# A change to a kernel

A Trainium2 kernel in raw Bass. Each change is traced through the code before it is run; then its result is given, and at the end why.

## The inputs

From the reference program:

~~~python
kernel_name = 'mk_recurrent_d2_jaxref_r8_fd8f37'
~~~

The reference program's inputs, by name, type and shape:

~~~text
L0_attn_x: float32 [4, 512, 512]
L0_attn_wq: float32 [512, 512]
L0_attn_wk: float32 [512, 128]
L0_attn_wv: float32 [512, 128]
L0_attn_wo: float32 [512, 512]
L0_ffn_W_gate: float32 [512, 8]
L0_ffn_b_gate: float32 [8]
L0_ffn_W_e: float32 [8, 512, 512]
L0_ffn_b_e: float32 [8, 512]
L1_attn_Lambda_ri: float32 [64, 2]
L1_attn_p_ri: float32 [64, 2]
L1_attn_q_ri: float32 [64, 2]
L1_attn_Vc_ri: float32 [64, 64, 2]
L1_attn_Ct_ri: float32 [1, 64, 2]
L1_attn_Bp: float32 [64, 1]
L1_attn_D: float32 [1]
L1_attn_log_step: float32 [1]
L1_ffn_weight: float32 [512, 512]
L1_ffn_weight_scale_inv: float32 [4, 4]
L1_ffn_bias: float32 [512]
~~~

## The kernel

This version passes the check below. Parts that the changes do not touch are left out, as marked.

~~~python
from contextlib import ExitStack
import numpy as np
import concourse.bass as bass
from concourse import mybir
from concourse.alu_op_type import AluOpType as ALU
ACT = mybir.ActivationFunctionType
AX = mybir.AxisListType
F32 = mybir.dt.float32
BF16 = mybir.dt.bfloat16
U32 = mybir.dt.uint32
F32R = mybir.dt.float32r
I32 = mybir.dt.int32
P = 128
NB, S, D = 4, 512, 512
# ... lines 15 to 19 left out
E, TOPK = 8, 2
NS = 64
MT = NT * TOPK + E - 1
# ... lines 23 to 26 left out
KVG = 2 * KV * HD + E
# ... lines 28 to 45 left out
    work, at = {}, 0
# ... lines 47 to 53 left out
UNITS, WORK = schedule()
# ... lines 55 to 60 left out
    first, last, at = times_of(0), times_of(KB - 1), {}
# ... lines 62 to 70 left out
for _name, _n in (("ident", P), ("mask", S), ("tri", P), ("cos", TPB * 8), ("sin", TPB * 8), ("s4", 16),
                  ("lower", E * E), ("i128", NT), ("i128m", MT + 1), ("tile", MT), ("iota", P), ("tilenum", TOPK * NT), ("part", 1), ("half", 1), ("eps", 1), ("minus", 1), ("sel", E), ("quarter", 1)):
# ... lines 73 to 75 left out
def constants():
# ... lines 77 to 90 left out
    put("lower", (np.arange(E)[None, :] < np.arange(E)[:, None]).reshape(1, -1))
# ... lines 92 to 96 left out
    put("part", p)
# ... lines 98 to 101 left out
    put("sel", np.arange(E)[None, :] == p[:, None] % 32)
# ... lines 103 to 105 left out
def due(n):
    return not isinstance(n, int) or n > 0
def nth(b, u):
    return b * (TPB // 2) + u // 2 + 1
def alone(e):
    e.nop(nofuse=True)
# ... lines 112 to 133 left out
def build(nc, x_d, wq_d, wk_d, wv_d, wo_d, wg_d, bg_d, we_d, be_d, lam_d, p_d, q_d, vct_d, ct_d, bp_d, dd_d,
          step_d, wft_d, sc_d, bf_d, const_d, dft_d, out_d):
    ctx = ExitStack()
    with ctx:
# ... lines 138 to 162 left out
        w_e = sb("w_e", [P, E, KB, D])
# ... lines 164 to 181 left out
        be3 = sb("be3", [P, D], BF16)
        sel_e = sb("sel_e", [P, E, P], BF16)
# ... lines 184 to 207 left out
        def parts(name, shape, space, word):
# ... lines 209 to 223 left out
        a_add = sems("a_add", 2)
# ... lines 225 to 229 left out
        qk_parts = parts("qk_parts", [P, 2, 2, NQK, 2 * P], "s_tok", 2 * NQK * P)
        qt_first = parts("qt_first", [P, HALF, S], "s_tok", 2 * NQK * P + 2 * 2 * NQK * 2 * P)
# ... lines 232 to 234 left out
        xh = parts("xh", [P, 2, KB, P], "arena", used[0])
        take([P, 2, KB, P])
        proj_high, proj_low = (parts(name, [P, KB * (D + KVG)], space, word)
                               for name, space, word in (("proj_high", "w_e", (E - E // NB) * KB * D), ("proj_low", "w_proj", 0)))
        assert D + KVG <= E // NB * D
        cut = KB * D
        wq_parts, wkvg_parts = ([w[:, span].rearrange("p (k n) -> p k n", k=KB) for w in (proj_high, proj_low)]
                                for span in (slice(0, cut), slice(cut, None)))
# ... lines 243 to 247 left out
        bgb = take([P, E])
        logit = take([P, NT, E])
        e_load = sem("e_load")
        be_load = sem("be_load")
# ... lines 252 to 256 left out
        above, equal = take([P, TPB, E, E]), take([P, TPB, E, E])
        rank = take([P, TPB, E])
# ... lines 259 to 270 left out
        xl = parts("xl", [P, 2, KB, P], "arena", RB_AT - 2 * D)
        picks = take([P, TOPK, NT, E], restart=RB_AT)
        first, second = picks[:, 0], picks[:, 1]
        take([P, 3, NT, E])
        pos = take([P, NT, E])
        chosen_b = take([P, NT, E], BF16)
        tiles_of, end_a, end_b = (take([P, E]) for _ in range(3))
# ... lines 278 to 282 left out
        compared = arena[:, RB_AT + 2 * NT * E:RB_AT + 2 * NT * E + MT * E]
# ... lines 284 to 293 left out
        ahead_of, count_of = bank[4][:, 0:P], bank[4][:, P:P + E]
# ... lines 295 to 304 left out
        def sp_a(e):
# ... lines 306 to 315 left out
            for part in range(3):
                e.dma_start(be_f[32 * part:32 * part + E, :], be_d).then_inc(be_load, 16)
# ... lines 318 to 333 left out
        def dve_a(e, st):
            v = nc.vector
            e.wait_ge(a_load, 32)
            def prepare(b, u):
# ... lines 338 to 340 left out
                if (b, u) == (0, 1):
# ... lines 342 to 344 left out
                    v.memset(be3[:, :], 0.0).then_inc(dve_steps, st.one())
# ... lines 346 to 348 left out
                if (b, u) == (0, 2):
                    v.tensor_copy(sel_e[:, :, :], const("sel").unsqueeze(2).to_broadcast([P, E, P])).then_inc(dve_steps, st.one())
            def ranks(b, piece):
                shape = [P, TPB, E, E]
# ... lines 353 to 360 left out
                if piece == 1:
                    e.wait_ge(dve_steps, st.count())
                    lower = const("lower").rearrange("p (e j) -> p e j", e=E).unsqueeze(1).to_broadcast(shape)
# ... lines 364 to 379 left out
            def moments(b, u):
                e.wait_ge(dve_steps, st.count())
                alone(e)
                v.bn_aggr(mv[:, u, :], stats[:, u, 0:6]).then_inc(a_stat[u % 2], 1)
            def split(w, parts_of_w, before):
                for k in range(KB):
                    e.wait_ge(a_high, before + k + 1)
                    v.tensor_tensor(parts_of_w[1][:, k, :], w[:, k, :], parts_of_w[0][:, k, :].bitcast(F32), ALU.subtract)\
                        .then_inc(a_low, 1)
            def low(b, u):
# ... lines 390 to 392 left out
                v.tensor_tensor(xl[:, u % 2].rearrange("p k t -> p (k t)"), turned_x(b, u)[:, :],
                                xh[:, u % 2].rearrange("p k t -> p (k t)").bitcast(F32), ALU.subtract).then_inc(a_xl[u % 2], 1)
            def rope(b, u, between=()):
                if due(at := 4 * (nth(b, u) - 1)):
                    e.wait_ge(a_add[u % 2], at)
# ... lines 398 to 403 left out
                        v.tensor_tensor(o4, x4, tab.to_broadcast([P, heads, 2, 8]), ALU.mult).then_inc(dve_steps, st.one())
                    if name == "q":
                        for n in between:
                            maxima(e, 0, 0, n)
                if isinstance(b, int) and (b, u) == (0, 3):
                    e.wait_ge(s4_b, 1)
                    v.tensor_copy(right_b[:, 0], bank[5][:, 3 * P:3 * P + 2 * NS].rearrange("p (n c) -> p n c", c=2)).then_inc(s4_be, 1)
                    e.wait_ge(s4_be, 1)
                e.wait_ge(dve_steps, st.count())
                v.tensor_tensor(logit[:, b * TPB + u, :], ps_kvg[u % 2][:, 2 * KV * HD:KVG], bgb, ALU.add)\
                    .then_inc(a_rope[u % 2], 1)
            def turned_low(b, u):
                e.wait_ge(a_qh, b * TPB + u + 1)
                high, low = (qk_parts[:, u // 2, c, :, (u % 2) * P:(u % 2 + 1) * P] for c in (0, 1))
                v.tensor_tensor(low, qk_turned, high.bitcast(F32), ALU.subtract).then_inc(a_ql, 1)
            def ahead(b, u, more, n, stage):
                if u + n < TPB or more:
                    stage(b + (u + n) // TPB, (u + n) % TPB)
            def sequence(b, more):
                for u in range(TPB):
                    if u == 3:
                        turned_low(b, 0)
                    elif due(b):
                        turned_low(b - 1, u + 1)
                    ahead(b, u, more, 3, statistics)
                    first = () if more else AHEAD[u]
                    for n in first[:1]:
                        maxima(e, 0, 0, n)
                    if first == AHEAD[-1]:
                        maxima_parts(e, st, 0, 0)
                        maxima_rows(e, 0, 0)
                    ahead(b, u, more, 1, low)
                    ahead(b, u, more, 3, moments)
                    rope(b, u, first[1:2])
                    for n in first[2:]:
                        maxima(e, 0, 0, n)
                    if isinstance(b, int):
                        prepare(b, u)
                    if due(b):
                        ranks(b - 1, u)
            for u in range(2):
                statistics(0, u)
                moments(0, u)
            split(wq, wq_parts, 0)
            low(0, 0)
            split(wkvg, wkvg_parts, KB)
            statistics(0, 2)
            moments(0, 2)
            st.close()
            sequence(0, True)
            st.close()
            with e.Fori(1, NB - 1) as b:
                st.enter(b, TPB * (1 + 4) + 7)
                sequence(b, True)
            st.leave(1, NB - 1)
            sequence(NB - 1, False)
            for piece in range(TPB):
                ranks(NB - 1, piece)
            for n in (0, 1):
                maxima(e, 0, 1, n)
            turned_low(NB - 1, 1)
            dve_slots(e, st)
# ... lines 466 to 474 stand in the diff
            dve_rows(e, st)
            for n in range(6, NJ):
                maxima(e, 0, 1, n)
            maxima_parts(e, st, 0, 1)
            maxima_rows(e, 0, 1)
            dve_experts(e, st)
            for n in (0, 1):
                maxima(e, 0, 2, n)
            e.wait_ge(r_chosen, NB)
            st.close()
        def act_s4_loads(e):
            for dst, src in ((lam_b, lam_d), (left_b[:, 0], ct_d.rearrange("o n c -> (o n) c")), (left_b[:, 1], q_d), (right_b[:, 1], p_d)):
                e.dma_start(dst, src.partition_broadcast(P)).then_inc(s4_load, 16)
            e.dma_start(vct[0:NS], vct_d).then_inc(s4_load, 16)
            e.dma_start(bp_c[0:NS], bp_d).then_inc(s4_load, 16)
            e.dma_start(log_step, step_d.partition_broadcast(P)).then_inc(s4_load, 16)
            e.dma_start(d_c, dd_d.partition_broadcast(P)).then_inc(s4_load, 16)
        def numerators(e, st, c):
            v = nc.vector
            e.wait_ge(s4_be, 1)
            shape = [P, 2, 2, NS]
            lr, li = (left_b[:, :, :, i].unsqueeze(2).to_broadcast(shape) for i in (0, 1))
            rr, ri = (right_b[:, :, :, i].unsqueeze(1).to_broadcast(shape) for i in (0, 1))
            v.tensor_tensor(num[:, c], lr, rr if c == 0 else ri, ALU.mult).then_inc(dve_steps, st.one())
            v.tensor_tensor(num_t, li, ri if c == 0 else rr, ALU.mult).then_inc(dve_steps, st.one())
            e.wait_ge(dve_steps, st.count())
            v.tensor_tensor(num[:, c], num[:, c], num_t, ALU.add if c == 0 else ALU.subtract).then_inc(dve_steps, st.one())
            e.wait_ge(dve_steps, st.count())
        def dve_s4(e, st, b, h):
            v = nc.vector
            if not (isinstance(b, int) and b == NB - 1):
                h -= 2
            def tt(out, a, b, op):
                v.tensor_tensor(out, a, b, op).then_inc(dve_steps, st.one())
                e.wait_ge(dve_steps, st.count())
            tab = const("s4").rearrange("p (c k) -> p c k", c=4)
            if h == 0:
                if isinstance(b, int) and b == 0:
                    e.wait_ge(s4_step, 1)
                v.tensor_copy(col[:, 0:4], tab[:, :, bass.ds(b, 1)]).then_inc(dve_steps, st.one())
                e.wait_ge(dve_steps, st.count())
                v.tensor_scalar(col[:, 4:6], col[:, 2:4], -1.0, None, ALU.mult).then_inc(dve_steps, st.one())
                v.tensor_scalar(col[:, 0:2], col[:, 0:2], inv_step, None, ALU.mult).then_inc(dve_steps, st.one())
                e.wait_ge(dve_steps, st.count())
                lam_r, lam_i = lam_b[:, :, 0], lam_b[:, :, 1]
                v.tensor_scalar(den_r, lam_r, col[:, 4:5], col[:, 0:1], ALU.mult, ALU.add).then_inc(dve_steps, st.one())
                v.tensor_scalar(den_a, lam_i, col[:, 3:4], None, ALU.mult).then_inc(dve_steps, st.one())
                v.tensor_scalar(den_i, lam_r, col[:, 5:6], col[:, 1:2], ALU.mult, ALU.add).then_inc(dve_steps, st.one())
                v.tensor_scalar(den_b, lam_i, col[:, 4:5], None, ALU.mult).then_inc(dve_steps, st.one())
                e.wait_ge(dve_steps, st.count())
                tt(den_r, den_r, den_a, ALU.add)
                tt(den_i, den_i, den_b, ALU.add)
            if h == 1:
                tt(den_a, den_r, den_r, ALU.mult)
                tt(den_b, den_i, den_i, ALU.mult)
                tt(den_a, den_a, den_b, ALU.add)
                v.reciprocal(den_a, den_a).then_inc(dve_steps, st.one())
                e.wait_ge(dve_steps, st.count())
                tt(den_r, den_r, den_a, ALU.mult)
                tt(den_i, den_i, den_a, ALU.mult)
            shape = [P, 4, NS]
            n_r, n_i = (num[:, c].rearrange("p l r n -> p (l r) n") for c in (0, 1))
            d_r, d_i = (d.unsqueeze(1).to_broadcast(shape) for d in (den_r, den_i))
            for c, x, y, op in ((0, n_r, n_i, ALU.add), (1, n_i, n_r, ALU.subtract)):
# ... lines 539 to 543 left out
                    v.tensor_reduce(part_sum[:, c], big[2], AX.X, ALU.add).then_inc(dve_steps, st.one())
                    e.wait_ge(dve_steps, st.count())
            if h == 5:
                v.tensor_copy(sums[:, :, bass.ds(b, 1), :], part_sum.unsqueeze(2)).then_inc(dve_steps, st.one())
                e.wait_ge(dve_steps, st.count())
            if h < 6 or not (isinstance(b, int) and b == NB - 1):
                return
            if h == 7:
                return
            shape = [P, KB, 2]
            h_r, h_i = (tab[:, c].unsqueeze(2).to_broadcast(shape) for c in (2, 3))
            s_r, s_i = sums[:, 0, :, 2:4], sums[:, 1, :, 2:4]
            tt(hx[:, 0], h_r, s_r, ALU.mult)
            tt(hx[:, 1], h_i, s_i, ALU.mult)
            tt(hx[:, 0], hx[:, 0], hx[:, 1], ALU.subtract)
            tt(hx[:, 1], h_r, s_i, ALU.mult)
            tt(hx[:, 2], h_i, s_r, ALU.mult)
            tt(hx[:, 1], hx[:, 1], hx[:, 2], ALU.add)
            y_r, y_i, x_r, x_i = hx[:, 0, :, 0], hx[:, 1, :, 0], hx[:, 0, :, 1], hx[:, 1, :, 1]
            v.tensor_scalar(x_r, x_r, 1.0, None, ALU.add).then_inc(dve_steps, st.one())
            e.wait_ge(dve_steps, st.count())
            tt(sq, x_r, x_r, ALU.mult)
            tt(w_r, x_i, x_i, ALU.mult)
            tt(sq, sq, w_r, ALU.add)
            v.reciprocal(sq, sq).then_inc(dve_steps, st.one())
            e.wait_ge(dve_steps, st.count())
            t0, t1 = hx[:, 3, :, 0], hx[:, 4, :, 0]
            for w, a, b, op in ((w_r, y_r, y_i, ALU.add), (w_i, y_i, y_r, ALU.subtract)):
                tt(t0, a, x_r, ALU.mult)
                tt(t1, b, x_i, ALU.mult)
                tt(w, t0, t1, op)
                tt(w, w, sq, ALU.mult)
            a_r, a_i = sums[:, 0, :, 1], sums[:, 1, :, 1]
            for c, x, y, op in ((0, w_r, w_i, ALU.subtract), (1, w_i, w_r, ALU.add)):
                tt(t0, a_r, x, ALU.mult)
                tt(t1, a_i, y, ALU.mult)
                tt(t0, t0, t1, op)
                tt(roots[:, c], sums[:, c, :, 0], t0, ALU.subtract)
            e.nop().then_inc(s4_roots, 1)
        def dve_taps(e, st):
            v = nc.vector
            e.wait_ge(s4_taps, 1)
            v.memset(taps[:, 0:P], 0.0).then_inc(dve_steps, st.one())
            v.tensor_copy(taps[:, P:P + D], bank[5]).then_inc(dve_steps, st.one())
            e.wait_ge(dve_steps, st.count())
            v.tensor_tensor(taps[:, P:P + 1], taps[:, P:P + 1], d_c, ALU.add).then_inc(s4_row, 1)
        def pe_s4(e):
            t = nc.tensor
            e.wait_ge(s4_bw, 1)
            t.matmul(bank[5][:, 3 * P:3 * P + 2 * NS], bp_w[0:NS, :], vct[0:NS].rearrange("p n c -> p (n c)"), start=True, stop=True).then_inc(s4_b, 1)
        def pe_taps(e, c):
            t = nc.tensor
            if c == 0:
                e.wait_ge(s4_roots, 1)
                e.wait_ge(c_dft, 32)
                e.wait_ge(b_m, NB * NG * NJ)
            for k in range(KB):
                i = t.matmul(bank[5], roots[:, c, k:k + 1].to_broadcast([P, P]), dft[c][:, k, :],
                             start=(c + k == 0), stop=(c + k == KB))
            if c == 1:
                i.then_inc(s4_taps, 1)
        def sp_taps(e):
            e.wait_ge(s4_row, 1)
# ... lines 607 to 612 stand in the diff
            def inverse_root(b, u):
                e.wait_ge(a_stat[u % 2], nth(b, u))
                g.tensor_tensor(rstd[:, u, :], mv[:, u, 1:2], const("eps"), ALU.add).then_inc(pool_steps, st.one())
                g.tensor_tensor(shift[:, u, :], mv[:, u, 0:1], const("minus"), ALU.mult).then_inc(pool_steps, st.one())
                e.wait_ge(pool_steps, st.count())
                g.tensor_tensor(rstd[:, u, :], rstd[:, u, :], const("half"), ALU.pow).then_inc(pool_steps, st.one())
                e.wait_ge(pool_steps, st.count())
                g.tensor_tensor(shift[:, u, :], shift[:, u, :], rstd[:, u, :], ALU.mult).then_inc(a_rstd[u % 2], 1)
            def constant_columns():
                e.wait_ge(a_rstd[0], 2)
                e.wait_ge(a_rstd[1], 1)
                g.memset(kt[32:64].bitcast(F32), 1.0).then_inc(b_init, 1)
                e.wait_ge(b_init, 1)
                g.memset(kt[96:P].bitcast(F32), 1.0).then_inc(b_init, 1)
                e.wait_ge(b_init, 2)
                g.memset(vb[:, :, :, HD:HD + 1], 1.0).then_inc(b_init, 1)
                e.wait_ge(b_init, 3)
                g.memset(vb[:, :, :, HD + 1:], 0.0).then_inc(b_init, 1)
                e.wait_ge(b_init, 4)
            def add(b, u):
                e.wait_ge(a_rope[u % 2], nth(b, u))
                if u >= 2 or due(b):
                    e.wait_ge(a_qt, b * TPB + u - 1)
                alone(e)
                for w, off, heads, inner in ((D, 0, H, HALF), (KV * HD, D, KV, 1)):
                    xc, xs = (rt[:, u % 2, i, off:off + w].rearrange("p (h r c d) -> p h r c d", h=heads // inner, r=inner, c=2)
                              for i in (0, 1))
                    o = qk_tok[:, u % 2, off:off + w].rearrange("p (h c d r) -> p h r c d", h=heads // inner, r=inner, c=2)
                    for c, op in ((0, ALU.subtract), (1, ALU.add)):
                        i = g.tensor_tensor(o[:, :, :, c, :], xc[:, :, :, c, :], xs[:, :, :, 1 - c, :], op)
                        i.then_inc(a_add[u % 2], 1)
            def sequence(b, more):
                for u in range(TPB):
# ... lines 646 to 651 stand in the diff
            st.close()
            sequence(0, True)
            st.close()
            with e.Fori(1, NB - 1) as b:
                st.enter(b, 3 * TPB)
                sequence(b, True)
            st.leave(1, NB - 1)
            sequence(NB - 1, False)
            st.close()
        def load_expert(e, x):
            for n in range(KB):
                e.dma_start(w_e[32 * n:32 * (n + 1), x], we_d[x].rearrange("(i k r) n -> i r k n", i=KB, k=KB)[n]).then_inc(e_load, 16)
        def act_a(e):
            def normalise(b, u):
                e.wait_ge(a_rstd[u % 2], nth(b, u))
                if due(at := nth(b, u) - 1):
                    e.wait_ge(a_tr[u % 2], at)
                if u >= 2:
                    e.wait_ge(a_store[u - 2], b * 16 + 16)
                elif due(at := b * 16):
                    e.wait_ge(a_store[u + 2], at)
                nc.scalar.activation(xn[:, u % 2, :], xin[:, u, :], ACT.Identity, bias=shift[:, u, :], scale=rstd[:, u, :])\
                    .then_inc(a_xn[u % 2], 1)
            def high_parts(w, parts_of_w):
                for k in range(KB):
                    nc.scalar.copy(parts_of_w[0][:, k, :], w[:, k, :]).then_inc(a_high, 1)
            def lift(b, u):
                e.wait_ge(a_tr[u % 2], nth(b, u))
                if due(at := nth(b, u) - 1):
                    e.wait_ge(a_kvg[u % 2], at)
                nc.scalar.copy(xh[:, u % 2].rearrange("p k t -> p (k t)"), turned_x(b, u)[:, :]).then_inc(a_xt[u % 2], 1)
            def value_columns(b, u):
                e.wait_ge(a_rope[u % 2], nth(b, u))
                nc.scalar.copy(v_tok[:, b, u, :], ps_kvg[u % 2][:, KV * HD:2 * KV * HD]).then_inc(a_v, 1)
            def turned_high(b, u):
                e.wait_ge(a_qt, b * TPB + u + 1)
                if due(at := b * 16):
                    e.wait_ge(a_ps[u // 2], at)
                high = qk_parts[:, u // 2, 0, :, (u % 2) * P:(u % 2 + 1) * P]
                nc.scalar.copy(high, qk_turned).then_inc(a_qh, 1)
            def behind(b, u, n, stage):
                if u >= n:
                    stage(b, u - n)
                elif due(b):
                    stage(b - 1, u - n + TPB)
            def sequence(b, more):
                for u in range(TPB):
                    if u + 1 < TPB or more:
                        lift(b + (u + 1) // TPB, (u + 1) % TPB)
                    if u + 2 < TPB or more:
                        normalise(b + (u + 2) // TPB, (u + 2) % TPB)
                    behind(b, u, 1, value_columns)
                    behind(b, u, 2, turned_high)
                    if not due(b) and u == 1:
                        e.wait_ge(a_w, 48)
                        act_s4_loads(e)
                    if not due(b) and u >= 2:
                        load_expert(e, u - 2)
                    elif isinstance(b, int) and b == NB - 1 and u % 2:
                        load_expert(e, NB + u // 2)
                    elif not isinstance(b, int) and u == 3:
                        x = bass.ds(b + 1, 1)
                        for n in range(KB):
                            e.dma_start(w_e[32 * n:32 * (n + 1), x], we_d[x].rearrange("x (i k r) n -> i r x k n", i=KB, k=KB)[n])\
                             .then_inc(e_load, 16)
                    if not due(b) and u == 3:
                        e.wait_ge(s4_load, 128)
                        nc.scalar.activation(inv_step, log_step, ACT.Exp, scale=-1.0).then_inc(s4_step, 1)
            normalise(0, 0)
            e.wait_ge(a_wq, 16)
            high_parts(wq, wq_parts)
            lift(0, 0)
            normalise(0, 1)
            e.wait_ge(a_w, 48)
            high_parts(wkvg, wkvg_parts)
            sequence(0, True)
            with e.Fori(1, NB - 1) as b:
                sequence(b, True)
            sequence(NB - 1, False)
            value_columns(NB - 1, TPB - 1)
            for par in range(2):
                e.wait_ge(a_add[par], 4 * NT // 2)
            e.wait_ge(r_chosen, NB)
            for n in (0, 1):
                exps(e, 0, 0, n)
# ... lines 737 to 744 stand in the diff
        def pe_a(e):
            t = nc.tensor
            e.wait_ge(a_load, 32)
            def turn(b, u):
                e.wait_ge(a_xn[u % 2], nth(b, u))
                if due(at := nth(b, u) - 1):
                    e.wait_ge(a_xl[u % 2], at)
                for k in range(KB):
                    i = t.transpose(turned_x(b, u)[:, k * P:(k + 1) * P], xn[:, u % 2, k * P:(k + 1) * P], ident)
                i.then_inc(a_tr[u % 2], 1)
            def turn_qk(b, u):
                e.wait_ge(a_add[u % 2], 4 * nth(b, u))
                if due(at := b * TPB + u):
                    e.wait_ge(a_ql, at)
                for k in range(NQK):
                    i = t.transpose(qk_turned[:, k, :], qk_tok[:, u % 2, k * P:(k + 1) * P], ident)
                i.then_inc(a_qt, 1)
            def sequence(b, more):
                for u in range(TPB):
                    if not more:
                        e.wait_ge(a_xl[u % 2], nth(b, u))
                    if u + 1 < TPB or more:
                        turn(b + (u + 1) // TPB, (u + 1) % TPB)
                    e.wait_ge(a_xl[u % 2], nth(b, u))
                    if due(at := nth(b, u) - 1):
                        e.wait_ge(a_rope[u % 2], at)
                    first = () if more else AHEAD[u]
                    for n in first[:1]:
                        scores_1(e, 0, 0, n)
                    for w, out, n, signal, first_block in ((wq_parts, ps_q, D, a_q, 0), (wkvg_parts, ps_kvg, KVG, a_kvg, KB)):
                        for k in range(KB):
                            if not due(b) and u == 0:
                                e.wait_ge(a_low, first_block + k + 1)
                            for x, part in ((xh, 0), (xl, 0), (xh, 1)):
                                i = t.matmul(out[u % 2][:, 0:n], x[:, u % 2, k, :], w[part][:, k, :],
                                             start=(k == 0 and x is xh and part == 0), stop=(k == KB - 1 and part == 1))
                        i.then_inc(signal[u % 2], 1)
                        for n in first[1:2] if signal is a_q else first[2:]:
                            scores_1(e, 0, 0, n)
                        if first == AHEAD[-1] and signal is a_q:
                            turn_maxima(e, 0, 0)
                        if signal is a_q:
                            if u >= 2:
                                turn_qk(b, u - 2)
                            elif due(b):
                                turn_qk(b - 1, u + 2)
                            if u >= 2 or due(b):
                                e.wait_ge(a_v, b * TPB + u - 1)
                            if not due(b) and u == 3:
                                pe_s4(e)
            turn(0, 0)
            sequence(0, True)
            with e.Fori(1, NB - 1) as b:
                sequence(b, True)
            sequence(NB - 1, False)
            scores(e, (0,), (0, 1), (), None)
            for par in range(2):
                e.wait_ge(a_rope[par], NT // 2)
            e.wait_ge(a_v, NT)
            scores(e, (1,), (0, 1), (), None)
            pe_route(e)
            scores(e, (), None, (0, 1), (0, 0))
# ... lines 807 to 823 left out
        def dve_slots(e, st):
# ... lines 825 to 832 left out
            ahead = ahead_of.rearrange("p (n e) -> p n e", e=E)
            counts = count_of
            cmp = compared[:, 0:E * NT].rearrange("p (e i) -> p e i", e=E)
            tt(cmp, counts.unsqueeze(2).to_broadcast([P, E, NT]), const("i128").unsqueeze(1).to_broadcast([P, E, NT]), ALU.is_gt)
            total(tiles_of, cmp)
            lower = compared[:, 0:E * E].rearrange("p (e j) -> p e j", e=E)
            tt(lower, tiles_of.unsqueeze(1).to_broadcast([P, E, E]), const("lower").rearrange("p (e j) -> p e j", e=E), ALU.mult)
            total(end_b, lower)
            v.tensor_tensor(end_a, end_b, tiles_of, ALU.add).then_inc(dve_steps, st.one())
            v.scalar_tensor_tensor(out=pos, in0=end_b.unsqueeze(1).to_broadcast([P, NT, E]), scalar=float(P), in1=ahead,
                                   op0=ALU.mult, op1=ALU.add).then_inc(dve_steps, st.one())
            e.wait_ge(dve_steps, st.count())
            tt(picks, picks, pos.unsqueeze(1).to_broadcast([P, TOPK, NT, E]), ALU.mult)
# ... lines 846 to 852 left out
            tt(slot_q, slot_f, slot_p, ALU.subtract)
        def dve_tiles(e, st):
# ... lines 855 to 862 left out
            v.tensor_scalar(of_tile[:, :, 0, :], of_tile[:, :, 0, :], const("part"), None, ALU.mult).then_inc(r_tile, 1)
# ... lines 864 to 867 left out
        def act_places(e):
            a, place_of = nc.scalar, slot_p.rearrange("p k n -> p (k n)")
            e.wait_ge(r_slots, 1)
            for n in range(ON_DVE, TOPK * NT):
                i = a.activation(of_place[:, n], const("iota"), ACT.Abs, bias=place_of[:, n:n + 1], scale=-1.0)
            i.then_inc(r_place_diff, 1)
            e.wait_ge(r_place_diff, 1)
            a.activation(of_place[:, ON_DVE:], of_place[:, ON_DVE:], ACT.Relu, bias=1.0, scale=-1.0).then_inc(r_place_high, 1)
# ... lines 876 to 890 left out
        def dve_experts(e, st):
            v = nc.vector
            e.wait_ge(r_slot_rows, 1)
            cmp = compared.rearrange("p (i e) -> p i e", e=E)
            v.tensor_tensor(cmp, end_a.unsqueeze(1).to_broadcast([P, MT, E]), const("tile").unsqueeze(2).to_broadcast([P, MT, E]), ALU.is_le)\
# ... lines 896 to 899 left out
            v.tensor_scalar(eid_f, eid_f, float(E - 1), None, ALU.min).then_inc(dve_steps, st.one())
            e.wait_ge(dve_steps, st.count())
            v.tensor_copy(eid_i[:, :], eid_f[0:1, :]).then_inc(r_eid, 1)
        def pe_route(e):
# ... lines 904 to 906 left out
            for n in range(NT):
                i = t.matmul(bank[4][:, (n + 1) * E:(NT + 1) * E], ones_b[:, :], chosen_b[:, n].unsqueeze(1).to_broadcast([P, NT - n, E]),
# ... lines 909 to 928 left out
        qt = parts("qt", [P, 2, 2, HALF, S], "arena", 0)
# ... lines 930 to 943 left out
        m_parts = parts("m_parts", [P, 2, 2, HALF * TPB], "arena", used[0])
# ... lines 945 to 947 left out
        be_f = take([P, D])
        xg += [be_f]
# ... lines 950 to 974 left out
        ROWS = 3 * HD
# ... lines 976 to 981 left out
        m_be = sem("m_be")
# ... lines 983 to 987 left out
            return S1_BANK[1 if (b, h) == (0, 0) else nth_of(NJ, b, h, n) % 3]
        def s2_bank(b, h, n):
            return S2_BANK[n % 2 if (b, h) == (0, 0) else nth_of(NJ, b, h, n) % 3]
        def load_first(e):
            e.wait_ge(b_init, 4)
            for half in range(2):
                e.wait_ge(a_ps[half], 16)
            q_rows = qk_d[0][:, 0:R * HD, :].rearrange("c (s i r) t -> c s i (r t)", s=2, r=HALF)
            k_rows = qk_d[0][:, D:D + 2 * HD, :].rearrange("c (g i) t -> c i g t", g=2)
            for s in range(2):
                for piece, (of_q, of_k) in enumerate(((0, 0), (0, 1), (1, 0))):
                    at = 64 * s + HD * piece
                    e.dma_start(kt[at:at + HD, 0].bitcast(F32), k_rows[of_k]).then_inc(b_first, 16)
                    e.dma_start(qt_first[at:at + HD].bitcast(F32).rearrange("i r t -> i (r t)"), q_rows[of_q, s]).then_inc(b_first, 16)
        def load_stacks(e, b, h):
            e.wait_ge(b_init, 4)
            for half in range(2):
                e.wait_ge(a_ps[half], 16 * (b + 1))
            if due(at := nth_of(NJ, b, h, -2 * NJ)):
                e.wait_ge(b_s2, at)
            if not due(b) and h == 0:
                for par in range(2):
                    e.wait_ge(a_xn[par], NT // 2)
            if not due(b) and h == 2:
                for u in (2, 3):
                    e.wait_ge(a_store[u], 16 * NB)
                for par in range(2):
                    e.wait_ge(a_kvg[par], NT // 2)
            buf = h // 2 % 2
            q_rows = qk_d[b][:, R * HD * h:R * HD * (h + 2), :].rearrange("c (g s i r) t -> c s i g (r t)", g=2, s=2, r=HALF)
            k_rows = qk_d[b][:, D + HD * h:D + HD * (h + 2), :].rearrange("c (g i) t -> c i g t", g=2)
            for s in range(2):
                for piece, (of_q, of_k) in enumerate(((0, 0), (0, 1), (1, 0))):
                    at = 64 * s + HD * piece
                    if (b, h) != (0, 0):
                        e.dma_start(kt[at:at + HD, buf].bitcast(F32), k_rows[of_k]).then_inc(b_ld[buf], 16)
                    e.dma_start(qt[at:at + HD, buf].bitcast(F32).rearrange("i g r t -> i g (r t)"), q_rows[of_q, s]).then_inc(b_ld[buf], 16)
        def maximum_rows(e, b, h, s):
            e.wait_ge(b_me, nth_of(1, b, h, 1))
            at = 64 * s + ROWS
            e.dma_start(qt[at:at + 2, h // 2 % 2, h % 2].bitcast(F32), m_rows[8 * TPB // 2 * s:8 * TPB // 2 * (s + 1), :]).then_inc(b_mr, 16)
        def pool_b(e, st):
            g = nc.gpsimd
            def values(b):
                if due(at := nth_of(4, b, 0, 0)):
                    e.wait_ge(b_pv, at)
                e.wait_ge(a_v, (b + 1) * TPB)
                alone(e)
                g.tensor_copy(vb[:, :, :, 0:HD], v_tok[:, b].rearrange("p t (h d) -> p t h d", h=KV)).then_inc(b_v, 1)
            def select(b, h, j):
                e.wait_ge(b_e, nth_of(NJ, b, h, SELECT_AFTER[j]))
                alone(e)
                diag = pt[:, :, BLOCKS.index((j, j))]
                g.affine_select(out=diag, in_=diag, compare_op=ALU.is_ge, fill=0.0, base=0,
                                pattern=[[0, 2], [0, HALF], [1, P]], channel_multiplier=-1).then_inc(b_sel, 1)
            def gather(m, of_quarters=range(KB)):
                if m > 1:
                    e.wait_ge(m_xt, m - 1)
                else:
                    for u in range(TPB):
                        e.wait_ge(a_store[u], 16 * NB)
                    e.wait_ge(r_slot_rows, 1)
                alone(e)
# ... lines 1051 to 1071 stand in the diff
                        values(b)
                    select(b, h, 0)
                    if (b, h) == (NB - 1, NG - 1):
                        rows(e, 0, 0)
                    before = [m for m in TURNS.get((*next_group(b, h, -1), 1), ()) if m + 2 < MT]
                    for m in before:
                        gather(m + 2, (0, 1))
                    select(b, h, 2)
                    for m in before:
                        gather(m + 2, (2, 3))
                    if (b, h) == (NB - 1, NG - 1):
                        rows(e, 0, 1)
                    select(b, h, 3)
                    select(b, h, 1)
                    if (b, h) == (0, 0):
                        gather(0)
                        gather(1)
                    for m in TURNS.get((b, h, 0), ()):
# ... lines 1090 to 1096 stand in the diff
        QUERIES_OF = ((3,), (3,), (2, 0), (2, 0), (1, 1))
        LOWEST = -3.0e38
        def first_half(n):
            return (n + 1) % 2, n // 2
        def maxima(e, b, h, n):
            v = nc.vector
            s, kind = first_half(n)
            if n == 0 and due(at := nth_of(1, b, h, 0)):
                e.wait_ge(b_mx, at)
            e.wait_ge(b_s1, nth_of(NJ, b, h, n + 1))
            scores_in = s1_bank(b, h, n)
            at, heads = 0, (0, 1) if kind == 4 else (kind % 2,) * 2
            queries = QUERIES_OF[kind]
            for r, q in zip(heads, queries):
                w = P * (q + 1)
                part = scores_in[:, at:at + w]
                i = v.tensor_tensor_reduce(out=part, in0=part, in1=const("mask")[:, S - w:], scale=1.0, scalar=LOWEST, op0=ALU.add, op1=ALU.max,
                                           accum_out=row_max[:, HALF * s + r, q:q + 1])
                at += w
            i.then_inc(b_m, 1)
        def maxima_parts(e, st, b, h):
            v = nc.vector
            e.wait_ge(b_m, nth_of(NJ, b, h, NJ))
            if due(at := nth_of(1, b, h, 0)):
                e.wait_ge(b_tm, at)
            e.wait_ge(dve_steps, st.count())
            rows = row_max.rearrange("p (s r) t -> p s (r t)", s=2)
            v.tensor_scalar(m_parts[:, :, 0], rows, -1.0, None, ALU.mult).then_inc(dve_steps, st.one())
            e.wait_ge(dve_steps, st.count())
            v.scalar_tensor_tensor(out=m_parts[:, :, 1], in0=rows, scalar=-1.0, in1=m_parts[:, :, 0].bitcast(F32),
                                   op0=ALU.mult, op1=ALU.subtract).then_inc(b_mx, 1)
        def maxima_rows(e, b, h):
            e.wait_ge(b_tm, nth_of(1, b, h, 1))
            if due(at := nth_of(32, b, h, 0)):
                e.wait_ge(b_mr, at)
            nc.vector.tensor_copy(m_rows, S1_BANK[nth_of(NJ, b, h, NJ + 2) % 3][0:2 * 2 * HALF * TPB, 0:P]).then_inc(b_me, 1)
        def dve_b(e, st):
            v = nc.vector
            def rows_of(b, h):
                e.wait_ge(b_pv, nth_of(4, b, h, 4))
                if due(at := nth_of(1, b, h, 0)):
                    e.wait_ge(b_on, at)
                v.transpose(oe.rearrange("p q c -> p (q c)"), bank[4]).then_inc(b_o, 1)
            def normalise(b, h):
                e.wait_ge(b_o, nth_of(1, b, h, 1))
                v.reciprocal(rsum, oe[:, :, HD]).then_inc(dve_steps, st.one())
                if h % 2 == 0 and due(at := b * PAIRS + h // 2):
                    e.wait_ge(b_o2, at)
                e.wait_ge(dve_steps, st.count())
                v.tensor_tensor(o2[:, :, h % 2 * HD:(h % 2 + 1) * HD], oe[:, :, 0:HD], rsum.unsqueeze(2).to_broadcast([P, QB, HD]), ALU.mult)\
                    .then_inc(b_on, 1)
            def pair_rows(b, i):
                e.wait_ge(b_on, nth_of(1, b, 2 * i, 2))
                if due(at := (b - 1 if i == 0 else b) * TPB):
                    e.wait_ge(b_p, at)
                v.transpose(ot[:, (b * PAIRS + i) % (PAIRS + 1)].rearrange("p t f -> p (t f)"), o2.rearrange("p q c -> p (q c)")).then_inc(b_o2, 1)
            def finish(b, h):
                rows_of(b, h)
                normalise(b, h)
                if h % 2:
                    pair_rows(b, h // 2)
            def expert_x(m):
                e.wait_ge(m_x[m % 2], 16 * KB * (m // 2 + 1))
# ... lines 1160 to 1247 left out
        def scores_1(e, b, h, n):
# ... lines 1249 to 1263 left out
            rows = slice(64 * s, 64 * s + ROWS)
            r, queries = None if kind == 4 else kind % 2, QUERIES_OF[kind]
            at = 0
            for x, q in enumerate(queries):
                w = P * (q + 1)
                i = t.matmul(s1_bank(b, h, n)[:, at:at + w], stack[rows, x if r is None else r, q * P:w],
                             kt[rows, h // 2 % 2, h % 2, 0:w], start=(x == 0), stop=True, skip_group_check=True)
                at += w
            i.then_inc(b_s1, 1)
        def scores_2(e, b, h, n):
# ... lines 1274 to 1283 left out
            rows = slice(64 * s, 64 * s + ROWS + 2)
            pair = PAIRED[i]
            queries = qt[rows, h // 2 % 2, h % 2].rearrange("p r (t q) -> p t r q", q=P)
            def keys(j):
                return kt[rows, h // 2 % 2, h % 2, j * P:(j + 1) * P]
# ... lines 1289 to 1316 left out
        def pe_b(e):
            t = nc.tensor
            def expert_of(tile):
                ex[tile] = e.value_load(eid_i[0:1, tile:tile + 1], min_val=0, max_val=E - 1)
            def bank_free(n):
                if n > 0:
                    kind, done = UNITS[n - 1]
                    e.wait_ge(m_ye if kind == "x" else b_s, done + 1)
            def expert(m, k):
                if k == 0:
                    if m == 0:
                        e.wait_ge(r_slot_rows, 1)
                        e.wait_ge(r_eid, 1)
                        e.wait_ge(e_load, 16 * KB * E)
                        e.wait_ge(m_be, 9)
                        expert_of(0)
                    t.matmul(bank[7], sel_e[:, ex[m], :], be3[:, :], start=True, stop=False)
# ... lines 1334 to 1381 left out
        def sp_b(e):
# ... lines 1383 to 1406 left out
            for x in (E - 2, E - 1):
# ... lines 1408 to 1422 left out
        c_xh = parts("c_xh", [P, 2, KB, P], "arena", 0)
        c_xl = parts("c_xl", [P, 2, KB, P], "arena", 2 * D)
        w_high = parts("w_high", [P, KB, D], "arena", OT_END)
        w_low = parts("w_low", [P, KB, D], "w_e", 0)
        toep_high = parts("toep_high", [P, D], "arena", OT_END + KB * D)
        toep_low = parts("toep_low", [P, D], "toep", 0)
# ... lines 1429 to 1434 left out
        c_bias = be_f
# ... lines 1436 to 1476 left out
        def rows(e, b, u):
# ... lines 1478 to 1483 left out
            alone(e)
# ... lines 1485 to 1488 left out
            alone(e)
            e.indirect_dma_start(c_y[:, u, 0, :], None, y_d, bass.IndirectOffsetOnAxis(ap=c_slot[:, u, 0, :], axis=0))\
             .then_inc(c_ga[u], 16)
        def more_rows(e, b, u):
            e.wait_ge(c_ga[u], 32 * b + 16)
            alone(e)
            e.indirect_dma_start(c_y[:, u, 0, :], None, y_d, bass.IndirectOffsetOnAxis(ap=c_slot[:, u, 1, :], axis=0),
                                 compute_op=ALU.add).then_inc(c_ga[u], 16)
        def pool_c(e, st):
# ... lines 1498 to 1503 left out
            for u in range(2, TPB):
                rows(e, 0, u)
            for u in range(2, TPB):
                more_rows(e, 0, u)
            for u in range(3):
                if u < 2:
                    rows(e, 1, u)
                inverse_root(0, u)
            more_rows(e, 1, 0)
            for b in range(NB):
                for u in range(TPB):
                    if TPB * b + u + 6 < NT:
                        rows(e, b + (u + 6) // TPB, (u + 6) % TPB)
# ... lines 1517 to 1520 left out
        def dve_scale(e):
# ... lines 1522 to 1533 left out
            for k in range(KB):
                e.wait_ge(c_ws, KB + k + 1)
                v.tensor_tensor(w_low[:, k], w_lin[:, k], w_high[:, k].bitcast(F32), ALU.subtract).then_inc(c_ws, 1)
        def dve_c(e, st):
# ... lines 1538 to 1545 left out
            def statistics(b, u):
                e.wait_ge(c_x1[u % 2], nth(b, u))
                alone(e)
                v.bn_stats(c_st[:, u, 0:6], s_tok[:, b, u, :]).then_inc(dve_steps, st.one())
            def moments(b, u):
                e.wait_ge(dve_steps, st.count())
                alone(e)
# ... lines 1553 to 1563 left out
            def low(b, u):
# ... lines 1565 to 1567 left out
                v.tensor_tensor(c_xl[:, u % 2].rearrange("p k t -> p (k t)"), bank[u % 2][:, :],
                                c_xh[:, u % 2].rearrange("p k t -> p (k t)").bitcast(F32), ALU.subtract).then_inc(c_lo[u % 2], 1)
# ... lines 1570 to 1616 left out
            v.tensor_tensor(toep_low[:, :], toep[:, :], toep_high[:, :].bitcast(F32), ALU.subtract).then_inc(c_ts, 1)
# ... lines 1618 to 1664 left out
        def pe_c(e, project):
# ... lines 1666 to 1676 left out
            def work(b, u):
# ... lines 1678 to 1681 left out
                for k in range(KB):
                    for n, (x, part) in enumerate(passes):
                        i = t.matmul(bank[2 + u % 2][:, :], x[:, u % 2, k, :], (w_high, w_low)[part][:, k, :],
                                     start=(k + n == 0), stop=(k + n == KB + 1))
                i.then_inc(c_lin[u % 2], 1)
                for k in range(KB):
                    for n, (x, part) in enumerate(passes):
                        i = t.matmul(bank[4 + u % 2][:, k * P:], x[:, u % 2, k, :],
                                     (toep_high, toep_low)[part][:, 0:D - k * P],
# ... lines 1691 to 1752 left out
~~~

## The check

Each version is built for the chip and then run in the instruction-level simulator with its race detector on. The run must end, and the outputs must be finite and agree with the reference within bounds. A version can fail by a data race, a semaphore race, a deadlock, NaN or inf, wrong values, a read of memory that it has not written, or a refusal by the build. The simulator fills memory that was never written with NaN and refuses most reads of bytes that still belong to an earlier tile. The race detector takes semaphore waits and drains, with what follows from them, as order. Queue order serves between TensorE's matmuls and transposes, except in the row-tile case below; on another engine it does not order a compute instruction's write after an earlier compute instruction's read, whatever the distance. It also counts as data races, when nothing orders them, two engines on one PSUM bank and 32-partition quadrant, reads included; two matmuls from different row tiles of one tiling mode into one bank and quadrant; and two Pool instructions in which different Q7 cores both read or both write the same 16 partitions, the cores being counted from each operand's start partition. A wait on an engine's compute instruction covers its earlier compute instructions. Most reads of SBUF or PSUM bytes last written under another tensor's name are refused, padding included.

## Change 1, to the kernel above

~~~diff
--- before.py
+++ after.py
@@ -466,9 +466,9 @@
             turned_low(NB - 1, 2)
             dve_tiles(e, st)
             dve_places(e)
-            turned_low(NB - 1, 3)
             for n in (2, 3):
                 maxima(e, 0, 1, n)
+            turned_low(NB - 1, 3)
             dve_tokens(e, st)
             for n in (4, 5):
                 maxima(e, 0, 1, n)
@@ -607,6 +607,21 @@
             e.dma_start(kpad_d, taps).then_inc(s4_out, 16)
             e.wait_ge(s4_out, 16)
             e.dma_start(toep[:, :], bass.AP(kpad_d.tensor, P, [[P + D - 1, P], [1, D]])).then_inc(s4_toep, 16)
+        def bias_parts(e, parts):
+            done = [sum(2 * part + 1 for part in range(parts[0]))]
+            e.wait_ge(be_load, 48)
+            for part in parts:
+                rows = slice(32 * part, 32 * part + E)
+                for cut in range(part + 1):
+                    alone(e)
+                    nc.gpsimd.tensor_copy(be3[rows, :], be_f[rows, :]).then_inc(m_be, 1)
+                    done[0] += 1
+                    e.wait_ge(m_be, done[0])
+                    if cut < part:
+                        alone(e)
+                        nc.gpsimd.tensor_tensor(be_f[rows, :], be_f[rows, :], be3[rows, :], ALU.subtract).then_inc(m_be, 1)
+                        done[0] += 1
+                        e.wait_ge(m_be, done[0])
         def pool_a(e, st):
             g = nc.gpsimd
             e.wait_ge(a_load, 32)
@@ -646,6 +661,9 @@
                     if u + 3 < TPB or more:
                         inverse_root(b + (u + 3) // TPB, (u + 3) % TPB)
                     add(b, u)
+                    if not due(b) and u >= 2:
+                        e.wait_ge(a_add[u % 2], 4 * nth(b, u))
+                        bias_parts(e, (0, 1) if u == 2 else (2,))
             for u in range(3):
                 inverse_root(0, u)
             constant_columns()
@@ -737,8 +755,8 @@
             turned_high(NB - 1, 2)
             for n in range(2, 6):
                 exps(e, 0, 0, n)
+            act_places(e)
             turned_high(NB - 1, 3)
-            act_places(e)
             for n in range(6, NJ):
                 exps(e, 0, 0, n)
             maximum_rows(e, 0, 1, 1)
@@ -1051,21 +1069,6 @@
                 for n in of_quarters:
                     e.indirect_dma_start(xg[m % 2][:, n * P:(n + 1) * P], None, xn_q,
                                          bass.IndirectOffsetOnAxis(ap=slots_i[:, n, m:m + 1], axis=0)).then_inc(m_x[m % 2], 16)
-            def bias_parts(parts):
-                e.wait_ge(be_load, 48)
-                for part in parts:
-                    rows = slice(32 * part, 32 * part + E)
-                    for cut in range(part + 1):
-                        alone(e)
-                        g.tensor_copy(be3[rows, :], be_f[rows, :]).then_inc(m_be, 1)
-                        done[0] += 1
-                        e.wait_ge(m_be, done[0])
-                        if cut < part:
-                            alone(e)
-                            g.tensor_tensor(be_f[rows, :], be_f[rows, :], be3[rows, :], ALU.subtract).then_inc(m_be, 1)
-                            done[0] += 1
-                            e.wait_ge(m_be, done[0])
-            done = [0]
             def go(b):
                 for h in range(NG):
                     if h == 0 and b > 0:
@@ -1090,7 +1093,6 @@
                         if m + 2 < MT:
                             gather(m + 2)
             values(0)
-            bias_parts((0, 1, 2))
             for b in range(NB):
                 go(b)
             st.close()
~~~

### Trace

1. The hunks, in order.
 - DVE tail: `turned_low(NB - 1, 3)` moves behind `maxima(e, 0, 1, 2)` and `maxima(e, 0, 1, 3)`. It touches `qk_turned`, `qk_parts`, `a_qh`, `a_ql`, `b_s1`, `b_m` and the S1 banks.
 - `bias_parts` becomes a function beside `pool_a`, taking `e`, with `done` computed from `parts[0]`. It touches `be3`, `be_f`, `be_load`, `m_be`.
 - The Pool sequence of phase A gains a wait on `a_add` and calls at u = 2 and 3 of block 0.
 - ACT tail: `act_places(e)` moves before `turned_high(NB - 1, 3)`. It touches `of_place`, `r_slots`, `r_place_diff`, `r_place_high`, `a_qt`, `a_qh`.
 - `pool_b`: the old `bias_parts`, its `done` and its call are removed.

2. Does the moved `turned_low` close a cycle on DVE? Suppose PE holds `scores_1(0,1,2)` until `a_ql` reaches 16; then `maxima(0,1,2)` waits on `b_s1` for ever. The natural reason would be that the score bank is also `qk_turned`.
 - Kinds run 0 to 4 with two halves, so NJ = 10. For (0,1) the bank index is (10 + n) % 3: n = 0, 1, 2, 3 give S1 banks 1, 2, 0, 1.
 - Bank 0: `maxima_rows(e, 0, 0)` reads `S1_BANK[nth_of(NJ, b, h, NJ + 2) % 3]`, index 12 % 3 = 0, inside the last block's sequence. The PE side, `turn_maxima(e, 0, 0)`, comes there just ahead of a `turn_qk`. So S1 bank 0 already serves scores while `qk_turned` is live.
 - Bank 1 carries the AHEAD scores in that same sequence.
 - Bank 2 is read by `maxima(e, 0, 1, 1)` before `turned_low(NB - 1, 1)`.
 None of the three can therefore be the last transposed tile's bank, and no printed line gives those scores a need for `a_ql` 16. (`nth_of` itself is unprinted; its uses fit per * group + n.)

3. What else waits on the last `a_ql`? `turn_qk(3,3)` waits for `a_ql` at b * TPB + u = 15, which `turned_low(NB - 1, 2)` supplies, still earlier on DVE. The final count 16 serves, among others, the stores of block 3, whereas the `scores_1` of group (0,1) read block 0's stacks (`load_stacks` with b = 0 needs `a_ps` 16). The PE order at lines 807 to 823 and the waits at 1249 to 1263 are left out. On the printed dependencies the graph stays acyclic.

4. ACT move: can `act_places` wait on something behind `turned_high(3,3)`? It waits `r_slots` 1, raised in the slot work that precedes DVE's `turned_low(NB - 1, 2)`, then on its own `r_place_diff`. DVE's `dve_places` also stands before any `turned_low(3,3)`. `turned_high(3,3)` needs `a_qt` 16, from PE, which needs `a_ql` 15. So ACT reaches it, raises `a_qh` to 16, and DVE's later `turned_low` passes.

5. The move takes the wait `a_qt` 16 away from in front of `act_places`. Could `of_place` lie on bytes that last transpose reads, `qk_tok`? DVE writes the `ON_DVE` share of `of_place` before `turned_low(3,3)` in either order, so that share never had this cover. ACT's share starts at `ON_DVE`; the address is in a left-out line, so it stays undecided and counts as residual risk. Rotating buffers `rt` are safe, since ACT earlier waits `a_add[par]` at 4 * NT // 2 for both parities.

6. Counts of `bias_parts`. For (0, 1), `done` starts at 0. Part 0 has one copy: 1. Part 1 has copy, subtract, copy: 4. For (2,), the start is 1 + 3 = 4; three copies and two subtracts give 9. PE waits `m_be` 9. Each instruction is waited on before the next, so no wait can be met by another's increment.

7. When is it called? `not due(b)` holds only for integer 0; the Fori value and 3 are due. So it runs once at u = 2 and once at u = 3. It adds nothing to `pool_steps`, so `st.enter(b, 3 * TPB)` is undisturbed.

8. `be3` is first cleared on DVE: `v.memset(be3[:, :], 0.0)` in `prepare` at (0,1). Is Pool's copy ordered after it? `add(0,2)` waits `a_rope[0]` at nth(0,2) = 2, raised by the logit add of `rope(0,2)`. DVE issues `prepare(0,1)` after `rope(0,1)` and before that, and `rope(0,2)` also waits `dve_steps` at `st.count()` before the logit add. The memset has finished; parts 0 and 1 follow it, part 2 later still.

9. Pool cores. Rows 32..39 and 64..71 start at another partition than 0, so the cores differ from those of the full-height `add` and `inverse_root`. The Trainium skill's GPSIMD page says consecutive Pool instructions are no barrier between Q7 cores. Before the call: `e.wait_ge(a_add[u % 2], 4 * nth(b, u))`. An `add` makes 2 × 2 increments; at u = 2 parity 0 has 4 + 4 = 8 = 4 * 2, at u = 3 parity 1 likewise 8. That covers the earlier `inverse_root` too. Afterwards the wait on `m_be` at 4 or 9 closes the tail before the next `inverse_root`.

10. `be_f`: loaded by SP in `sp_a` with three DMAs of 16, waited as 48. The load stands at body level before the later stretch of `sp_a`; lines 306 to 315 are unprinted, but nothing printed makes it depend on Pool's `add(0,2)`. Its bytes already had to survive from that load to the end of phase A, so reading them earlier only shortens the live range. The in-place subtract is seen by Pool alone.

11. Removed block: the waits gone from `pool_b` are `be_load` and `m_be` up to 9. What leaned on them? `gather` writing `xg`, which includes `be_f`, comes from the Pool queue after phase A's own wait on 9. `values(0)` is full-height like `select`, so the same cores serve the same partitions. PE still waits `m_be` 9, and the memset is ordered through Pool.

12. Names and operands: `be_f` and `m_be` are closure variables of `build`, assigned at unindented levels of its body, as `sp_a` already relies on for `be_f`. `parts` as a parameter only shadows. Operands are unchanged SBUF tensors, legal on Pool.

13. Weighing: no fault follows from printed lines. The riskiest new access is Pool's early write of `be3` after the DVE memset, closed by `e.wait_ge(a_rope[u % 2], nth(b, u))` in `add(0,2)`. What remains is `of_place`'s address and the hidden PE order. The forecast is a pass.

Verdict before the run: it passes the check (chance of passing: 82 in 100).

### Result

The version passed the check. It also gave the right result on a Trainium2 chip.

## Why change 1 passed

A near version failed with a data race:

~~~text
RaceCondition: Serialization hazard (Pool instruction with Q7 core 4 reading SBUF partitions 64-79 then Pool instruction with Q7 core 0 reading SBUF partitions 64-79): the earlier instruction is Pool instruction #57 and engine Pool is only synchronized with Pool instructions through #52 when the current instruction issues; two Q7 cores both reading, or both writing, the same 16 SBUF partitions at the same time can corrupt data and hang the Pool engine (seen on trn2 hardware). Make the Pool engine wait for the earlier instruction's completion before it issues the current one.
Earlier instruction:
[cut]
~~~

From that version to this one:

~~~diff
--- before.py
+++ after.py
@@ -663,4 +663,5 @@
                     add(b, u)
                     if not due(b) and u >= 2:
+                        e.wait_ge(a_add[u % 2], 4 * nth(b, u))
                         bias_parts(e, (0, 1) if u == 2 else (2,))
             for u in range(3):
~~~

The weak place is `bias_parts(e, ... (2,))` at u = 3 of block 0. Its first instruction copies `be_f[rows, :]` from partition 64, so Q7 core 0 reads partitions 64-79. Just before it, `add(0, 3)` issues four full-height `tensor_tensor` instructions whose core 4 reads the same partitions. The settled checker rule forbids two different cores reading the same 16 partitions without a completion wait or a drain between the instructions; the Trainium skill's GPSIMD page says that consecutive Pool instructions are no barrier between Q7 cores.

The added line `e.wait_ge(a_add[u % 2], 4 * nth(b, u))` closes it. Each `add` makes four increments and nth(0, 3) is 2, so 8 means that the adds are complete.

The near version lacks only that line. Its message names core 4 then core 0 on partitions 64-79, instruction #57 earlier, synchronized through #52: likely one of the adds of `add(0, 3)` and the part 2 copy. Synchronization stops before the adds, because the last wait that covers Pool instructions is the `pool_steps` wait inside `inverse_root`; the `a_rope` and `a_qt` waits that follow it in `add(0, 3)` stand before its adds and cannot cover them. At u = 2 the near version was already covered: part 0 starts at partition 0, uses the same cores, and its `m_be` wait precedes part 1.

The trace in hindsight. The forecast was right. Step 9 decided it: it found the shifted start partitions, quoted the `a_add` wait and counted 8 for both parities, which recounts correctly.

One false remark: step 2 says "S1 bank 0 already serves scores"; in that sequence the printed line is `maxima_rows`, which reads the rows that `turn_maxima` leaves there. The conclusion about the bank is unaffected.

Steps 3, 5 and 10 leaned on left-out lines: PE order, the address of `of_place` and the body of `dve_places`, and the place of the load in `sp_a`. The pass settles these for the checker, and the chip run gave the right result.

To carry over. When Pool work on operands starting at partition 32 or 64 is moved behind full-height Pool instructions, check for a completion wait before its first instruction. An earlier piece that starts at partition 0 and is waited on can cover one call and leave another call open.
